# A change to a kernel

A Trainium2 kernel in raw Bass. Each change is traced through the code before it is run; then its result is given, and at the end why.

## The inputs

From the reference program:

~~~python
kernel_name = 'mk_adj_resnorm_d2_adj_r2_9e1e99'
~~~

The reference program's inputs, by name, type and shape:

~~~text
x: float32 [64, 128, 256]
adj: float32 [64, 128, 128]
L0_gnn_Wv: float32 [256, 256]
L0_gnn_bv: float32 [256]
L0_gnn_aw: float32 [512, 1]
L0_gnn_ab: float32 [1]
L0_gnn_Wk: float32 [3, 256, 256]
L0_gnn_bk: float32 [3, 256]
L1_gnn_Wq_w: float32 [256, 256]
L1_gnn_Wq_b: float32 [256]
L1_gnn_Wk_w: float32 [256, 256]
L1_gnn_Wk_b: float32 [256]
L1_gnn_Wv_w: float32 [256, 256]
L1_gnn_Wv_b: float32 [256]
~~~

## The kernel

This version passes the check below. Parts that the changes do not touch are left out, as marked.

~~~python
from contextlib import ExitStack
import concourse.bass as bass
from concourse import mybir
F32 = mybir.dt.float32
F32R = mybir.dt.float32r
BF16 = mybir.dt.bfloat16
ALU = mybir.AluOpType
ACT = mybir.ActivationFunctionType
B, N, D = 64, 128, 256
PG = 2
PAIRS = B // PG
C = D // 128
SLOPE = 0.2
ROW_EPS = 1e-12
LN_EPS = 1e-5
UNROLL = 4
LAGS = 4
W_COLS = 3 * D + 4
Z_COLS = D + 4
V_COLS = D + 2
VS_COLS = V_COLS + N
class Pair:
    def __init__(self, base, shift):
        self.base, self.shift = base, shift
    def exists(self):
        return not isinstance(self.base, int) or 0 <= self.base + self.shift < PAIRS
    def slot(self, ring):
        return (self.base + self.shift if isinstance(self.base, int) else self.shift) % ring
    def index(self):
        return self.base + self.shift
    def count(self, per_pair, extra):
        if isinstance(self.base, int):
            return per_pair * (self.base + self.shift) + extra
        return self.base * per_pair + (per_pair * self.shift + extra)
    def turns(self, ring, extra):
        whole = 16 * (self.shift // ring + extra) if not isinstance(self.base, int) else None
        if whole is None:
            return 16 * ((self.base + self.shift) // ring + extra)
        return self.base * (16 // ring) + whole
    def has(self, before):
        return not isinstance(self.base, int) or self.base + self.shift - before >= 0
def run_steps(engine, step):
    for p in range(UNROLL):
        step([Pair(0, p - lag) for lag in range(LAGS + 1)])
    with engine.Fori(UNROLL, PAIRS, UNROLL) as i:
        for k in range(UNROLL):
            step([Pair(i, k - lag) for lag in range(LAGS + 1)])
    for p in range(PAIRS, PAIRS + LAGS):
        step([Pair(0, p - lag) for lag in range(LAGS + 1)])
def wait(engine, sem, value):
    if not isinstance(value, int) or value > 0:
        engine.wait_ge(sem, value)
def two_layer_graph_kernel(nc, x, xt, adjt, columns, Wv0t, ab, Wk0, bk0, Wq1, Wk1, Wv1t, bv1, out):
    with ExitStack() as ctx:
        def sb(name, shape, dt=F32):
            return ctx.enter_context(nc.sbuf_tensor(name, shape, dt))
        def psum(name, shape):
            return ctx.enter_context(nc.psum_tensor(name, shape, F32))
        def sem(name):
            return ctx.enter_context(nc.semaphore(name))
        w_raw = sb("w_raw", [128, C, W_COLS])
        w_hi, w_lo = (sb(n, [128, C, W_COLS], F32R) for n in ("w_hi", "w_lo"))
        wv0t_raw = sb("wv0t_raw", [128, C, D])
        wq1_raw = sb("wq1_raw", [128, C, D])
        wk1_raw = sb("wk1_raw", [128, C, D])
        v_raw = sb("v_raw", [128, C, V_COLS])
        m_hi, m_lo = (sb(n, [128, C, D], F32R) for n in ("m_hi", "m_lo"))
        cols = sb("cols", [128, C, 5])
        ab_all = sb("ab_all", [128, 1])
        s_const = sb("s_const", [128, 4])
        u_col = sb("u_col", [128, C])
        c_const = sb("c_const", [128, 1])
        bv_all = sb("bv_all", [128, D])
        bias_raw = sb("bias_raw", [128, D])
        bias_rest = sb("bias_rest", [128, D])
        bias_hi, bias_mid, bias_low, bias_parts = (
            sb(n, [128, D], BF16) for n in ("bias_hi", "bias_mid", "bias_low", "bias_parts"))
# ... lines 78 to 81 left out
        xt_in = sb("xt_in", [128, 4, C, PG, N])
# ... lines 83 to 85 left out
        xt_hi, xt_lo = (sb(n, [128, 4, C, PG, N], F32R) for n in ("xt_hi", "xt_lo"))
# ... lines 87 to 100 left out
        gv_hi, gv_lo = (sb(n, [128, PG, C, VS_COLS], F32R) for n in ("gv_hi", "gv_lo"))
# ... lines 102 to 115 left out
        xg = psum("xg", [128, C, PG, N])
        vo = psum("vo", [128, PG, 2 * D])
        spread_n = spread[:, 0:PG * N].rearrange("p (g n) -> p g n", g=PG)
        row_sum = spread[:, PG * N:PG * N + PG]
        small, small1 = z[:, 0], z[:, 1]
        ld_w, ld_cols, ld_m, ld_v, ld_bias = (
            sem(n) for n in ("ld_w", "ld_cols", "ld_m", "ld_v", "ld_bias"))
        consts_set, bias_zero, ident_set = (
            sem(n) for n in ("consts_set", "bias_zero", "ident_set"))
        setup_mm, setup_cols, setup_hi, setup_lo, bias_split = (
            sem(n) for n in ("setup_mm", "setup_cols", "setup_hi", "setup_lo", "bias_split"))
        xt_loaded = [sem(f"xt_loaded{n}") for n in range(4)]
        x_loaded = [sem(f"x_loaded{n}") for n in range(4)]
        adjt_loaded = [sem(f"adjt_loaded{n}") for n in range(4)]
        stored = [sem(f"stored{n}") for n in range(2)]
        xt_hi_set, xt_lo_set = sem("xt_hi_set"), sem("xt_lo_set")
# ... lines 132 to 150 left out
        by_chunk = "(c p) n -> p c n"
        block = ctx.enter_context(nc.Block())
        @block.sync
        def _(sp):
            def load(q):
                if q.has(4):
                    sp.wait_ge(xt_lo_set, q.count(1, -3))
                sp.dma_start(xt_in[:, q.slot(4)], xt[q.index()]).then_inc(xt_loaded[q.slot(4)], 16)
                if q.has(4):
                    sp.wait_ge(y1_set, q.count(1, -3))
                sp.dma_start(x_in[:, q.slot(4)], x[q.index()]).then_inc(x_loaded[q.slot(4)], 16)
                if q.has(4):
                    sp.wait_ge(w_set, q.count(1, -3))
                sp.dma_start(adjt_in[:, q.slot(4)], adjt[q.index()]).then_inc(adjt_loaded[q.slot(4)], 16)
            def store(q):
                sp.wait_ge(y_out_set, q.count(1, 1))
                sp.dma_start(out[q.index()], y_out[:, q.slot(2)]).then_inc(stored[q.slot(2)], 16)
            for n in range(UNROLL + 1):
                load(Pair(0, n))
            with sp.Fori(0, PAIRS - UNROLL - 4, UNROLL) as i:
                for k in range(UNROLL):
                    load(Pair(i, k + UNROLL + 1))
                    store(Pair(i, k))
            for n in range(PAIRS - UNROLL - 4, PAIRS):
                if n + UNROLL + 1 < PAIRS:
                    load(Pair(0, n + UNROLL + 1))
                store(Pair(0, n))
            for n in range(2):
                sp.wait_ge(stored[n], 16 * (PAIRS // 2 + 1))
        @block.gpsimd
        def _(pool):
            nc.gpsimd.memset(bias_raw[:], 0.0).then_inc(bias_zero, 1)
            nc.gpsimd.memset(ident[:], 0.0).then_inc(ident_set, 1)
            nc.gpsimd.memset(ones_col[:], 1.0).then_inc(consts_set, 1)
            nc.gpsimd.memset(ones_bf[:], 1.0).then_inc(consts_set, 1)
            nc.gpsimd.memset(minus_half[:], -0.5).then_inc(consts_set, 1)
            pool.wait_ge(ident_set, 1)
            nc.gpsimd.affine_select(out=ident[:], in_=ident[:], compare_op=ALU.not_equal, fill=1.0, base=0,
                                    pattern=[[-1, 128]], channel_multiplier=1).then_inc(ident_set, 1)
            pool.wait_ge(consts_set, 3)
            pool.wait_ge(ld_v, 32)
            def step(pair):
                q = pair[3]
                if q.exists():
                    pool.wait_ge(x1_set, q.count(1, 1))
                    for g in range(PG):
                        last = nc.gpsimd.tensor_tensor(x1_bv[:, q.slot(2), g], x1[:, g], bv_all[:], ALU.add)
                    last.then_inc(x1_bv_set, 1)
                q = pair[0]
                if q.exists():
                    pool.wait_ge(xt_hi_set, q.count(1, 1))
                    nc.gpsimd.tensor_tensor(xt_lo[:, q.slot(4)], xt_in[:, q.slot(4)],
                                            xt_hi[:, q.slot(4)].bitcast(F32), ALU.subtract).then_inc(xt_lo_set, 1)
                q = pair[1]
                if q.exists():
                    pool.wait_ge(adjt_loaded[q.slot(4)], q.turns(4, 1))
                    pool.wait_ge(e_max_set, q.count(1, 1))
                    nc.gpsimd.tensor_tensor(alpha[:], adjt_in[:, q.slot(4)], e_max[:], ALU.mult).then_inc(alpha_set, 1)
                q = pair[2]
                if q.exists():
                    pool.wait_ge(var1_set, q.count(1, 1))
                    nc.gpsimd.tensor_tensor(rstd1[:], var_eps1[:], minus_half[:], ALU.pow).then_inc(rstd1_set, 1)
                    pool.wait_ge(rstd1_set, q.count(1, 1))
                    nc.gpsimd.tensor_tensor(shift1[:], minus_mean1[:], rstd1[:], ALU.mult).then_inc(shift1_set, 1)
                q = pair[3]
                if q.exists():
                    pool.wait_ge(vs_read, q.count(2, 2))
                    nc.gpsimd.tensor_tensor(w_all[:], adjt_in[:, q.slot(4)], e_score[:], ALU.mult).then_inc(w_set, 1)
                q = pair[4]
                if q.exists():
                    pool.wait_ge(var2_set, q.count(1, 1))
                    nc.gpsimd.tensor_tensor(rstd2[:], var_eps2[:], minus_half[:], ALU.pow).then_inc(rstd2_set, 1)
                q = pair[3]
                if q.exists():
                    pool.wait_ge(wt_hi_set, q.count(1, 1))
                    nc.gpsimd.tensor_tensor(wt_lo[:], w_all[:], wt_hi[:].bitcast(F32), ALU.subtract).then_inc(wt_lo_set, 1)
                q = pair[4]
                if q.exists():
                    pool.wait_ge(rstd2_set, q.count(1, 1))
                    nc.gpsimd.tensor_tensor(shift2[:], minus_mean2[:], rstd2[:], ALU.mult).then_inc(shift2_set, 1)
            run_steps(pool, step)
        @block.scalar
        def _(act):
            act.dma_start(cols[:], columns).then_inc(ld_cols, 16)
            act.dma_start(wv0t_raw[:], Wv0t.rearrange(by_chunk, p=128)).then_inc(ld_cols, 16)
            act.dma_start(ab_all[:], ab.partition_broadcast(128)).then_inc(ld_cols, 16)
            for n in range(3):
                act.dma_start(w_raw[:, :, n * D:(n + 1) * D], Wk0[n].rearrange(by_chunk, p=128)).then_inc(ld_w, 16)
            act.wait_ge(bias_zero, 1)
            for r in (0, 32, 64):
                act.dma_start(bias_raw[r:r + 3, :], bk0).then_inc(ld_bias, 16)
            act.dma_start(wq1_raw[:], Wq1.rearrange(by_chunk, p=128)).then_inc(ld_m, 16)
            act.dma_start(wk1_raw[:], Wk1.rearrange(by_chunk, p=128)).then_inc(ld_m, 16)
            act.dma_start(v_raw[:, :, 0:D], Wv1t.rearrange(by_chunk, p=128)).then_inc(ld_v, 16)
            act.dma_start(bv_all[:], bv1.partition_broadcast(128)).then_inc(ld_v, 16)
            act.wait_ge(ld_w, 48)
            act.wait_ge(setup_cols, 2)
            nc.scalar.copy(w_hi[:], w_raw[:]).then_inc(setup_hi, 1)
            act.wait_ge(setup_mm, 2)
            nc.scalar.copy(m_hi[:], u[:]).then_inc(setup_hi, 1)
            act.wait_ge(setup_cols, 4)
            for g in range(PG):
                nc.scalar.copy(gv_hi[:, g, :, 0:V_COLS], v_raw[:]).then_inc(setup_hi, 1)
            def step(pair):
                q = pair[0]
                if q.exists():
                    act.wait_ge(xt_loaded[q.slot(4)], q.turns(4, 1))
                    nc.scalar.copy(xt_hi[:, q.slot(4)], xt_in[:, q.slot(4)]).then_inc(xt_hi_set, 1)
                q = pair[3]
                if q.exists():
                    act.wait_ge(g_mm, q.count(1, 1))
# ... lines 262 to 269 left out
                        last = nc.scalar.activation(e_slope[:, g], spread_n[:, g], ACT.Exp,
                                                    bias=s_cols[:, g, 2:3], scale=SLOPE)
                    last.then_inc(e_set, 1)
                q = pair[3]
                if q.exists():
                    act.wait_ge(vs_mm, q.count(2, 1))
                    nc.scalar.activation(e_score[:, 0], vo[:, 0, V_COLS:VS_COLS], ACT.Exp)
                    nc.scalar.activation(e_c[:, 0:1], vo[:, 0, D:D + 1], ACT.Exp, bias=c_const[:])
                    nc.scalar.copy(v_hi[:, 0, 0:D], vo[:, 0, 0:D]).then_inc(vs_read, 1)
                    act.wait_ge(vs_mm, q.count(2, 2))
                    nc.scalar.activation(e_score[:, 1], vo[:, 1, V_COLS:VS_COLS], ACT.Exp)
                    nc.scalar.activation(e_c[:, 1:2], vo[:, 1, D:D + 1], ACT.Exp, bias=c_const[:])
                    nc.scalar.copy(v_hi[:, 1, 0:D], vo[:, 1, 0:D]).then_inc(vs_read, 1)
                q = pair[2]
                if q.exists():
# ... lines 285 to 306 left out
                if q.exists():
                    act.wait_ge(z_mm, q.count(2, 2))
                    nc.scalar.copy(z_hi[:, q.slot(2), 1], z[:, 1, 0:D]).then_inc(z_hi_set, 1)
                q = pair[4]
                if q.exists():
                    act.wait_ge(stored[q.slot(2)], q.turns(2, 1))
                    act.wait_ge(shift2_set, q.count(1, 1))
                    for g in range(PG):
# ... lines 315 to 318 left out
                if q.exists():
                    act.wait_ge(u_mm, q.count(1, 1))
                    nc.scalar.copy(u_hi[:], u[:]).then_inc(u_hi_set, 1)
            act.wait_ge(setup_lo, 1)
            run_steps(act, step)
        @block.vector
        def _(dve):
            nc.vector.memset(w_raw[:, :, W_COLS - 1:W_COLS], 0.0).then_inc(stored[0], 16)
            nc.vector.memset(v_raw[:, :, V_COLS - 1:V_COLS], 0.0).then_inc(stored[1], 16)
            nc.vector.memset(v_hi[:, :, D:D + 1].bitcast(F32), 1.0)
            nc.vector.memset(v_hi[:, :, D + 1:D + 2].bitcast(F32), 0.0)
            nc.vector.memset(v_lo[:, :, D:D + 2].bitcast(F32), 0.0)
            nc.vector.memset(s_const[:, 3:4], 0.0).then_inc(setup_cols, 1)
            dve.wait_ge(setup_mm, 1)
            wji = small[:, 0:2 * C].rearrange("p (c n) -> p c n", n=2)
            nc.vector.tensor_copy(w_raw[:, :, 3 * D:3 * D + 2], wji)
            nc.vector.tensor_scalar(w_raw[:, :, 3 * D + 2:3 * D + 3], wji[:, :, 0:1], SLOPE, None,
                                    ALU.mult).then_inc(setup_cols, 1)
            dve.wait_ge(ld_cols, 48)
            nc.vector.tensor_scalar(s_const[:, 0:1], small[:, 8:9], ab_all[:], None, ALU.add)
            nc.vector.tensor_scalar(s_const[:, 2:3], small[:, 8:9], ab_all[:], SLOPE, ALU.add, ALU.mult)
            nc.vector.tensor_copy(s_const[:, 1:2], small[:, 9:10])
            dve.wait_ge(setup_mm, 3)
            nc.vector.tensor_copy(u_col[:], small1[:, 16:16 + C])
            nc.vector.tensor_copy(c_const[:], small1[:, 24:25]).then_inc(setup_cols, 1)
            dve.wait_ge(ld_v, 32)
            nc.vector.tensor_copy(v_raw[:, :, D:D + 1],
                                  small1[:, 20:20 + C].rearrange("p (c n) -> p c n", n=1)).then_inc(setup_cols, 1)
            dve.wait_ge(setup_hi, 1)
            nc.vector.tensor_tensor(w_lo[:], w_raw[:], w_hi[:].bitcast(F32), ALU.subtract).then_inc(setup_lo, 1)
            dve.wait_ge(setup_hi, 2)
            nc.vector.tensor_tensor(m_lo[:], u[:], m_hi[:].bitcast(F32), ALU.subtract).then_inc(setup_lo, 1)
            dve.wait_ge(setup_hi, 2 + PG)
            for g in range(PG):
                nc.vector.tensor_tensor(gv_lo[:, g, :, 0:V_COLS], v_raw[:], gv_hi[:, g, :, 0:V_COLS].bitcast(F32),
                                        ALU.subtract).then_inc(setup_lo, 1)
            dve.wait_ge(ld_bias, 48)
            nc.vector.tensor_copy(bias_hi[:], bias_raw[:]).then_inc(bias_split, 1)
            dve.wait_ge(bias_split, 1)
            nc.vector.tensor_tensor(bias_rest[:], bias_raw[:], bias_hi[:], ALU.subtract).then_inc(bias_split, 1)
            dve.wait_ge(bias_split, 2)
            nc.vector.tensor_copy(bias_mid[:], bias_rest[:]).then_inc(bias_split, 1)
            dve.wait_ge(bias_split, 3)
            nc.vector.tensor_tensor(bias_low[:], bias_rest[:], bias_mid[:], ALU.subtract).then_inc(bias_split, 1)
            dve.wait_ge(bias_split, 4)
            nc.vector.tensor_copy(bias_parts[0:32], bias_hi[0:32]).then_inc(bias_split, 1)
            nc.vector.tensor_copy(bias_parts[32:64], bias_mid[32:64]).then_inc(bias_split, 1)
            nc.vector.tensor_copy(bias_parts[64:128], bias_low[64:128]).then_inc(bias_split, 1)
            def step(pair):
                q = pair[2]
                if q.exists():
                    dve.wait_ge(x1t_hi_set, q.count(1, 1))
                    nc.vector.tensor_tensor(x1t_lo[:], xg[:], x1t_hi[:].bitcast(F32), ALU.subtract).then_inc(x1t_lo_set, 1)
                q = pair[0]
                if q.exists():
                    dve.wait_ge(z_hi_set, q.count(2, 1))
                    nc.vector.tensor_tensor(s_cols[:, 0], z[:, 0, D:Z_COLS], s_const[:], ALU.add)
                    nc.vector.tensor_tensor(z_lo[:, q.slot(2), 0], z[:, 0, 0:D], z_hi[:, q.slot(2), 0].bitcast(F32),
                                            ALU.subtract).then_inc(z_lo_set, 1)
                    dve.wait_ge(z_hi_set, q.count(2, 2))
                    nc.vector.tensor_tensor(s_cols[:, 1], z[:, 1, D:Z_COLS], s_const[:], ALU.add)
                    nc.vector.tensor_tensor(z_lo[:, q.slot(2), 1], z[:, 1, 0:D], z_hi[:, q.slot(2), 1].bitcast(F32),
                                            ALU.subtract).then_inc(z_lo_set, 1)
                q = pair[3]
                if q.exists():
# ... lines 384 to 412 left out
                if q.exists():
                    dve.wait_ge(e_set, q.count(1, 1))
                    nc.vector.tensor_tensor(e_max[:], e_full[:], e_slope[:], ALU.max).then_inc(e_max_set, 1)
                q = pair[1]
                if q.exists():
                    dve.wait_ge(x_loaded[q.slot(4)], q.turns(4, 1))
                    dve.wait_ge(h_mm, q.count(1, 1))
                    nc.vector.scalar_tensor_tensor(out=y1[:], in0=h[:], scalar=0.0, in1=x_in[:, q.slot(4)],
                                                   op0=ALU.max, op1=ALU.add).then_inc(y1_set, 1)
                    dve.wait_ge(y1_set, q.count(1, 1))
                    for g in range(PG):
# ... lines 424 to 427 left out
                if q.exists():
                    dve.wait_ge(row_sum_mm, q.count(1, 1))
                    nc.vector.tensor_scalar(row_sum_eps[:], row_sum, ROW_EPS, None, ALU.add).then_inc(row_sum_set, 1)
                q = pair[1]
                if q.exists():
# ... lines 433 to 463 left out
                if q.exists():
# ... lines 465 to 468 left out
                    nc.vector.tensor_scalar(minus_mean2[:], mean_var2[:, :, 0], -1.0, None, ALU.mult)
                    nc.vector.tensor_scalar(var_eps2[:], mean_var2[:, :, 1], LN_EPS, None, ALU.add).then_inc(var2_set, 1)
                q = pair[2]
                if q.exists():
                    dve.wait_ge(vs_read, q.count(2, 2))
                    nc.vector.tensor_tensor(v_lo[:, 1, 0:D], vo[:, 1, 0:D], v_hi[:, 1, 0:D].bitcast(F32),
                                            ALU.subtract).then_inc(v_lo_set, 1)
                q = pair[0]
                if q.exists():
                    dve.wait_ge(t_hi_set, q.count(1, 1))
                    nc.vector.tensor_tensor(t_lo[:], t_all[:], t_hi[:].bitcast(F32), ALU.subtract).then_inc(t_lo_set, 1)
            run_steps(dve, step)
        @block.tensor
        def _(pe):
            mm = nc.tensor.matmul
            def split_product(to, stationary, moving, start, stop):
                terms = [(s[i], m[j]) for s, m in zip(stationary, moving) for i, j in ((0, 0), (0, 1), (1, 0))]
                for n, (s, m) in enumerate(terms):
                    last = mm(to, s, m, start=start and n == 0, stop=stop and n == len(terms) - 1,
                              skip_group_check=True)
                return last
            pe.wait_ge(ld_cols, 48)
            for c in range(C):
                for o in range(C):
                    last = mm(small[:, 2 * c:2 * c + 2], wv0t_raw[:, o, c * 128:(c + 1) * 128], cols[:, o, 0:2],
                              start=(o == 0), stop=(o == C - 1))
            for o in range(C):
                last = mm(small[:, 8:10], cols[:, o, 2:3].to_broadcast([128, 128]), cols[:, o, 0:2],
                          start=(o == 0), stop=(o == C - 1))
            last.then_inc(setup_mm, 1)
            pe.wait_ge(ld_m, 32)
            for c in range(C):
                for o in range(C):
                    last = mm(u[:, c], wq1_raw[:, o, c * 128:(c + 1) * 128], wk1_raw[:, o, :],
                              start=(o == 0), stop=(o == C - 1))
            last.then_inc(setup_mm, 1)
            for c in range(C):
                for o in range(C):
                    mm(small1[:, 16 + c:17 + c], wk1_raw[:, o, c * 128:(c + 1) * 128], cols[:, o, 3:4],
                       start=(o == 0), stop=(o == C - 1))
                for o in range(C):
                    mm(small1[:, 20 + c:21 + c], wq1_raw[:, o, c * 128:(c + 1) * 128], cols[:, o, 4:5],
                       start=(o == 0), stop=(o == C - 1))
            for o in range(C):
                last = mm(small1[:, 24:25], cols[:, o, 3:4].to_broadcast([128, 128]), cols[:, o, 4:5],
                          start=(o == 0), stop=(o == C - 1))
            last.then_inc(setup_mm, 1)
            pe.wait_ge(ident_set, 2)
            pe.wait_ge(consts_set, 3)
            pe.wait_ge(bias_split, 7)
            pe.wait_ge(setup_lo, 2 + PG)
            def weights(lo, hi):
                return [(w_hi[:, c, lo:hi], w_lo[:, c, lo:hi]) for c in range(C)]
            def xt_of(q, g):
                return [(xt_hi[:, q.slot(4), c, g], xt_lo[:, q.slot(4), c, g]) for c in range(C)]
            def values_and_scores(g):
                split_product(vo[:, g, 0:VS_COLS], [(x1t_hi[:, c, g], x1t_lo[:, c, g]) for c in range(C)],
                              [(gv_hi[:, g, c], gv_lo[:, g, c]) for c in range(C)], True, True).then_inc(vs_mm, 1)
            def step(pair):
                q = pair[1]
                if q.exists():
                    pe.wait_ge(z_lo_set, q.count(2, 2))
                    for g in range(PG):
                        last = nc.tensor.transpose(spread_n[:, g], s_cols[:, g, 1:2].to_broadcast([128, N]), ident[:])
                    last.then_inc(s_spread_mm, 1)
                q = pair[2]
                if q.exists():
                    wait(pe, y1_set, q.count(1, 0))
                    for g in range(PG):
                        mm(h[:, g], ones_bf[:], bias_parts[:], start=g == 0, stop=False, skip_group_check=True)
                        split_product(h[:, g], xt_of(q, g), weights(0, D), False, False)
                    pe.wait_ge(u_lo_set, q.count(1, 1))
                    for g in range(PG):
                        last = split_product(h[:, g], [(t_hi[:, g], t_lo[:, g])], [(u_hi[:, g], u_lo[:, g])], False, g == PG - 1)
                    last.then_inc(h_mm, 1)
                q = pair[3]
                if q.exists():
                    pe.wait_ge(g_lo_set, q.count(1, 1))
                    wait(pe, y2_set, q.count(1, 0))
                    values_and_scores(0)
                q = pair[1]
                if q.exists():
                    pe.wait_ge(alpha_set, q.count(1, 1))
                    for g in range(PG):
                        last = mm(row_sum[:, g:g + 1], alpha[:, g], ones_col[:], start=True, stop=True)
                    last.then_inc(row_sum_mm, 1)
                q = pair[3]
                if q.exists():
                    values_and_scores(1)
                q = pair[0]
                if q.exists():
                    pe.wait_ge(xt_lo_set, q.count(1, 1))
                    split_product(z[:, 0, 0:Z_COLS], xt_of(q, 0), weights(2 * D, W_COLS), True, True).then_inc(z_mm, 1)
                q = pair[1]
                if q.exists():
                    pe.wait_ge(row_inv_set, q.count(1, 1))
                    for g in range(PG):
                        last = nc.tensor.transpose(spread_n[:, g], row_inv[:, g:g + 1].to_broadcast([128, N]), ident[:])
# ... lines 567 to 570 left out
                if q.exists():
                    pe.wait_ge(x1_set, q.count(1, 1))
                    for g in range(PG):
                        for c in range(C):
# ... lines 575 to 580 left out
                if q.exists():
                    pe.wait_ge(t_lo_set, q.count(1, 1))
                    for g in range(PG):
                        last = split_product(u[:, g], [(t_hi[:, g], t_lo[:, g])], [(z_hi[:, q.slot(2), g], z_lo[:, q.slot(2), g])], False, g == PG - 1)
                    last.then_inc(u_mm, 1)
                q = pair[3]
                if q.exists():
                    pe.wait_ge(wt_lo_set, q.count(1, 1))
                    pe.wait_ge(v_lo_set, q.count(2, 2))
                    for g in range(PG):
                        last = split_product(vo[:, g, 0:V_COLS], [(wt_hi[:, g], wt_lo[:, g])],
                                             [(v_hi[:, g], v_lo[:, g])], True, True)
                    last.then_inc(o_mm, 1)
                q = pair[2]
                if q.exists():
                    pe.wait_ge(x1t_lo_set, q.count(1, 1))
                    for c in range(C):
                        last = split_product(
                            xg[:, c], [(m_hi[:, k, c * 128:(c + 1) * 128], m_lo[:, k, c * 128:(c + 1) * 128]) for k in range(C)],
# ... lines 600 to 602 left out
def kernel(**inputs):
# ... lines 604 to 626 left out
    for name, value in arrays.items():
        value = np.ascontiguousarray(value)
        feed[f"in_{name}"] = value
        args.append(nc.dram_tensor(f"in_{name}", value.shape, F32, kind="ExternalInput").ap())
    args.append(nc.dram_tensor("out", (PAIRS, N, PG, D), F32, kind="ExternalOutput").ap())
# ... lines 632 to 635 left out
~~~

## The check

Each version is built for the chip and then run in the instruction-level simulator with its race detector on. The run must end, and the outputs must be finite and agree with the reference within bounds. A version can fail by a data race, a semaphore race, a deadlock, NaN or inf, wrong values, a read of memory that it has not written, or a refusal by the build. The simulator fills memory that was never written with NaN and refuses most reads of bytes that still belong to an earlier tile.

## Change 1, to the kernel above

~~~diff
--- before.py
+++ after.py
@@ -28,6 +28,8 @@
         return (self.base + self.shift if isinstance(self.base, int) else self.shift) % ring
     def index(self):
         return self.base + self.shift
+    def is_first(self):
+        return isinstance(self.base, int) and self.base + self.shift == 0
     def count(self, per_pair, extra):
         if isinstance(self.base, int):
             return per_pair * (self.base + self.shift) + extra
@@ -117,13 +119,14 @@
         vo = psum("vo", [128, PG, 2 * D])
         spread_n = spread[:, 0:PG * N].rearrange("p (g n) -> p g n", g=PG)
         row_sum = spread[:, PG * N:PG * N + PG]
-        small, small1 = z[:, 0], z[:, 1]
-        ld_w, ld_cols, ld_m, ld_v, ld_bias = (
-            sem(n) for n in ("ld_w", "ld_cols", "ld_m", "ld_v", "ld_bias"))
-        consts_set, bias_zero, ident_set = (
-            sem(n) for n in ("consts_set", "bias_zero", "ident_set"))
-        setup_mm, setup_cols, setup_hi, setup_lo, bias_split = (
-            sem(n) for n in ("setup_mm", "setup_cols", "setup_hi", "setup_lo", "bias_split"))
+        s_setup, m_setup, u_setup = xg[:, 0, 0], vo[:, :, 0:D], h[:, 0]
+        ld_w = [sem(f"ld_w{n}") for n in range(3)]
+        ld_cols, ld_ab, ld_m, ld_v, ld_bias = (sem(n) for n in ("ld_cols", "ld_ab", "ld_m", "ld_v", "ld_bias"))
+        consts_set, bias_zero, ident_set = (sem(n) for n in ("consts_set", "bias_zero", "ident_set"))
+        s_setup_mm, m_setup_mm, s_cols_ready, s_const_set, m_cols_ready = (
+            sem(n) for n in ("s_setup_mm", "m_setup_mm", "s_cols_ready", "s_const_set", "m_cols_ready"))
+        w_hi_set, w_lo_set, m_hi_set, m_lo_set, bias_split = (
+            sem(n) for n in ("w_hi_set", "w_lo_set", "m_hi_set", "m_lo_set", "bias_split"))
         xt_loaded = [sem(f"xt_loaded{n}") for n in range(4)]
         x_loaded = [sem(f"x_loaded{n}") for n in range(4)]
         adjt_loaded = [sem(f"adjt_loaded{n}") for n in range(4)]
@@ -152,20 +155,43 @@
         block = ctx.enter_context(nc.Block())
         @block.sync
         def _(sp):
-            def load(q):
+            def load_xt(q):
                 if q.has(4):
                     sp.wait_ge(xt_lo_set, q.count(1, -3))
                 sp.dma_start(xt_in[:, q.slot(4)], xt[q.index()]).then_inc(xt_loaded[q.slot(4)], 16)
+            def load_x(q):
                 if q.has(4):
                     sp.wait_ge(y1_set, q.count(1, -3))
                 sp.dma_start(x_in[:, q.slot(4)], x[q.index()]).then_inc(x_loaded[q.slot(4)], 16)
+            def load_adjt(q):
                 if q.has(4):
                     sp.wait_ge(w_set, q.count(1, -3))
                 sp.dma_start(adjt_in[:, q.slot(4)], adjt[q.index()]).then_inc(adjt_loaded[q.slot(4)], 16)
+            def load(q):
+                load_xt(q)
+                load_x(q)
+                load_adjt(q)
             def store(q):
                 sp.wait_ge(y_out_set, q.count(1, 1))
                 sp.dma_start(out[q.index()], y_out[:, q.slot(2)]).then_inc(stored[q.slot(2)], 16)
-            for n in range(UNROLL + 1):
+            sp.dma_start(wv0t_raw[:], Wv0t.rearrange(by_chunk, p=128)).then_inc(ld_cols, 16)
+            load_xt(Pair(0, 0))
+            sp.dma_start(ab_all[:], ab.partition_broadcast(128)).then_inc(ld_ab, 16)
+            sp.dma_start(w_raw[:, :, D:2 * D], Wk0[1].rearrange(by_chunk, p=128)).then_inc(ld_w[1], 16)
+            load_adjt(Pair(0, 0))
+            sp.dma_start(wq1_raw[:], Wq1.rearrange(by_chunk, p=128)).then_inc(ld_m, 16)
+            sp.dma_start(wk1_raw[:], Wk1.rearrange(by_chunk, p=128)).then_inc(ld_m, 16)
+            sp.dma_start(w_raw[:, :, 0:D], Wk0[0].rearrange(by_chunk, p=128)).then_inc(ld_w[0], 16)
+            load_xt(Pair(0, 1))
+            sp.wait_ge(bias_zero, 1)
+            for r in (0, 32, 64):
+                sp.dma_start(bias_raw[r:r + 3, :], bk0).then_inc(ld_bias, 16)
+            sp.dma_start(v_raw[:, :, 0:D], Wv1t.rearrange(by_chunk, p=128)).then_inc(ld_v, 16)
+            load_x(Pair(0, 0))
+            load_adjt(Pair(0, 1))
+            sp.dma_start(bv_all[:], bv1.partition_broadcast(128)).then_inc(ld_v, 16)
+            load_x(Pair(0, 1))
+            for n in range(2, UNROLL + 1):
                 load(Pair(0, n))
             with sp.Fori(0, PAIRS - UNROLL - 4, UNROLL) as i:
                 for k in range(UNROLL):
@@ -188,10 +214,24 @@
             nc.gpsimd.affine_select(out=ident[:], in_=ident[:], compare_op=ALU.not_equal, fill=1.0, base=0,
                                     pattern=[[-1, 128]], channel_multiplier=1).then_inc(ident_set, 1)
             pool.wait_ge(consts_set, 3)
-            pool.wait_ge(ld_v, 32)
+            def split_biases():
+                pool.wait_ge(ld_bias, 48)
+                nc.gpsimd.tensor_copy(bias_hi[:], bias_raw[:]).then_inc(bias_split, 1)
+                pool.wait_ge(bias_split, 1)
+                nc.gpsimd.tensor_tensor(bias_rest[:], bias_raw[:], bias_hi[:], ALU.subtract).then_inc(bias_split, 1)
+                pool.wait_ge(bias_split, 2)
+                nc.gpsimd.tensor_copy(bias_mid[:], bias_rest[:]).then_inc(bias_split, 1)
+                pool.wait_ge(bias_split, 3)
+                nc.gpsimd.tensor_tensor(bias_low[:], bias_rest[:], bias_mid[:], ALU.subtract).then_inc(bias_split, 1)
+                for n, (part, first, end) in enumerate(((bias_hi, 0, 32), (bias_mid, 32, 64), (bias_low, 64, 128))):
+                    pool.wait_ge(bias_split, 4 + n)
+                    nc.gpsimd.tensor_copy(bias_parts[first:end], part[first:end]).then_inc(bias_split, 1)
+                pool.wait_ge(bias_split, 7)
             def step(pair):
                 q = pair[3]
                 if q.exists():
+                    if q.is_first():
+                        pool.wait_ge(ld_v, 32)
                     pool.wait_ge(x1_set, q.count(1, 1))
                     for g in range(PG):
                         last = nc.gpsimd.tensor_tensor(x1_bv[:, q.slot(2), g], x1[:, g], bv_all[:], ALU.add)
@@ -201,6 +241,8 @@
                     pool.wait_ge(xt_hi_set, q.count(1, 1))
                     nc.gpsimd.tensor_tensor(xt_lo[:, q.slot(4)], xt_in[:, q.slot(4)],
                                             xt_hi[:, q.slot(4)].bitcast(F32), ALU.subtract).then_inc(xt_lo_set, 1)
+                    if q.is_first():
+                        split_biases()
                 q = pair[1]
                 if q.exists():
                     pool.wait_ge(adjt_loaded[q.slot(4)], q.turns(4, 1))
@@ -232,30 +274,29 @@
         @block.scalar
         def _(act):
             act.dma_start(cols[:], columns).then_inc(ld_cols, 16)
-            act.dma_start(wv0t_raw[:], Wv0t.rearrange(by_chunk, p=128)).then_inc(ld_cols, 16)
-            act.dma_start(ab_all[:], ab.partition_broadcast(128)).then_inc(ld_cols, 16)
-            for n in range(3):
-                act.dma_start(w_raw[:, :, n * D:(n + 1) * D], Wk0[n].rearrange(by_chunk, p=128)).then_inc(ld_w, 16)
-            act.wait_ge(bias_zero, 1)
-            for r in (0, 32, 64):
-                act.dma_start(bias_raw[r:r + 3, :], bk0).then_inc(ld_bias, 16)
-            act.dma_start(wq1_raw[:], Wq1.rearrange(by_chunk, p=128)).then_inc(ld_m, 16)
-            act.dma_start(wk1_raw[:], Wk1.rearrange(by_chunk, p=128)).then_inc(ld_m, 16)
-            act.dma_start(v_raw[:, :, 0:D], Wv1t.rearrange(by_chunk, p=128)).then_inc(ld_v, 16)
-            act.dma_start(bv_all[:], bv1.partition_broadcast(128)).then_inc(ld_v, 16)
-            act.wait_ge(ld_w, 48)
-            act.wait_ge(setup_cols, 2)
-            nc.scalar.copy(w_hi[:], w_raw[:]).then_inc(setup_hi, 1)
-            act.wait_ge(setup_mm, 2)
-            nc.scalar.copy(m_hi[:], u[:]).then_inc(setup_hi, 1)
-            act.wait_ge(setup_cols, 4)
-            for g in range(PG):
-                nc.scalar.copy(gv_hi[:, g, :, 0:V_COLS], v_raw[:]).then_inc(setup_hi, 1)
+            act.dma_start(w_raw[:, :, 2 * D:3 * D], Wk0[2].rearrange(by_chunk, p=128)).then_inc(ld_w[2], 16)
+            def split_x(q):
+                act.wait_ge(xt_loaded[q.slot(4)], q.turns(4, 1))
+                nc.scalar.copy(xt_hi[:, q.slot(4)], xt_in[:, q.slot(4)]).then_inc(xt_hi_set, 1)
+            split_x(Pair(0, 0))
+            for n in (2, 1):
+                act.wait_ge(ld_w[n], 16)
+                nc.scalar.copy(w_hi[:, :, n * D:(n + 1) * D], w_raw[:, :, n * D:(n + 1) * D]).then_inc(w_hi_set, 1)
+            act.wait_ge(s_cols_ready, 1)
+            nc.scalar.copy(w_hi[:, :, 3 * D:], w_raw[:, :, 3 * D:]).then_inc(w_hi_set, 1)
+            act.wait_ge(ld_w[0], 16)
+            nc.scalar.copy(w_hi[:, :, 0:D], w_raw[:, :, 0:D]).then_inc(w_hi_set, 1)
+            def split_attention_weights():
+                act.wait_ge(m_setup_mm, 1)
+                nc.scalar.copy(m_hi[:], m_setup).then_inc(m_hi_set, 1)
+                act.wait_ge(m_cols_ready, 1)
+                for g in range(PG):
+                    nc.scalar.copy(gv_hi[:, g, :, 0:V_COLS], v_raw[:]).then_inc(m_hi_set, 1)
             def step(pair):
                 q = pair[0]
                 if q.exists():
-                    act.wait_ge(xt_loaded[q.slot(4)], q.turns(4, 1))
-                    nc.scalar.copy(xt_hi[:, q.slot(4)], xt_in[:, q.slot(4)]).then_inc(xt_hi_set, 1)
+                    if not q.is_first():
+                        split_x(q)
                 q = pair[3]
                 if q.exists():
                     act.wait_ge(g_mm, q.count(1, 1))
@@ -270,6 +311,8 @@
                         last = nc.scalar.activation(e_slope[:, g], spread_n[:, g], ACT.Exp,
                                                     bias=s_cols[:, g, 2:3], scale=SLOPE)
                     last.then_inc(e_set, 1)
+                    if q.is_first():
+                        split_attention_weights()
                 q = pair[3]
                 if q.exists():
                     act.wait_ge(vs_mm, q.count(2, 1))
@@ -319,7 +362,6 @@
                 if q.exists():
                     act.wait_ge(u_mm, q.count(1, 1))
                     nc.scalar.copy(u_hi[:], u[:]).then_inc(u_hi_set, 1)
-            act.wait_ge(setup_lo, 1)
             run_steps(act, step)
         @block.vector
         def _(dve):
@@ -328,42 +370,39 @@
             nc.vector.memset(v_hi[:, :, D:D + 1].bitcast(F32), 1.0)
             nc.vector.memset(v_hi[:, :, D + 1:D + 2].bitcast(F32), 0.0)
             nc.vector.memset(v_lo[:, :, D:D + 2].bitcast(F32), 0.0)
-            nc.vector.memset(s_const[:, 3:4], 0.0).then_inc(setup_cols, 1)
-            dve.wait_ge(setup_mm, 1)
-            wji = small[:, 0:2 * C].rearrange("p (c n) -> p c n", n=2)
+            nc.vector.memset(s_const[:, 3:4], 0.0)
+            def low_w(lo, hi, nth):
+                dve.wait_ge(w_hi_set, nth)
+                nc.vector.tensor_tensor(w_lo[:, :, lo:hi], w_raw[:, :, lo:hi], w_hi[:, :, lo:hi].bitcast(F32),
+                                        ALU.subtract).then_inc(w_lo_set, 1)
+            low_w(2 * D, 3 * D, 1)
+            low_w(D, 2 * D, 2)
+            dve.wait_ge(s_setup_mm, 1)
+            wji = s_setup[:, 0:2 * C].rearrange("p (c n) -> p c n", n=2)
             nc.vector.tensor_copy(w_raw[:, :, 3 * D:3 * D + 2], wji)
             nc.vector.tensor_scalar(w_raw[:, :, 3 * D + 2:3 * D + 3], wji[:, :, 0:1], SLOPE, None,
-                                    ALU.mult).then_inc(setup_cols, 1)
-            dve.wait_ge(ld_cols, 48)
-            nc.vector.tensor_scalar(s_const[:, 0:1], small[:, 8:9], ab_all[:], None, ALU.add)
-            nc.vector.tensor_scalar(s_const[:, 2:3], small[:, 8:9], ab_all[:], SLOPE, ALU.add, ALU.mult)
-            nc.vector.tensor_copy(s_const[:, 1:2], small[:, 9:10])
-            dve.wait_ge(setup_mm, 3)
-            nc.vector.tensor_copy(u_col[:], small1[:, 16:16 + C])
-            nc.vector.tensor_copy(c_const[:], small1[:, 24:25]).then_inc(setup_cols, 1)
-            dve.wait_ge(ld_v, 32)
-            nc.vector.tensor_copy(v_raw[:, :, D:D + 1],
-                                  small1[:, 20:20 + C].rearrange("p (c n) -> p c n", n=1)).then_inc(setup_cols, 1)
-            dve.wait_ge(setup_hi, 1)
-            nc.vector.tensor_tensor(w_lo[:], w_raw[:], w_hi[:].bitcast(F32), ALU.subtract).then_inc(setup_lo, 1)
-            dve.wait_ge(setup_hi, 2)
-            nc.vector.tensor_tensor(m_lo[:], u[:], m_hi[:].bitcast(F32), ALU.subtract).then_inc(setup_lo, 1)
-            dve.wait_ge(setup_hi, 2 + PG)
-            for g in range(PG):
-                nc.vector.tensor_tensor(gv_lo[:, g, :, 0:V_COLS], v_raw[:], gv_hi[:, g, :, 0:V_COLS].bitcast(F32),
-                                        ALU.subtract).then_inc(setup_lo, 1)
-            dve.wait_ge(ld_bias, 48)
-            nc.vector.tensor_copy(bias_hi[:], bias_raw[:]).then_inc(bias_split, 1)
-            dve.wait_ge(bias_split, 1)
-            nc.vector.tensor_tensor(bias_rest[:], bias_raw[:], bias_hi[:], ALU.subtract).then_inc(bias_split, 1)
-            dve.wait_ge(bias_split, 2)
-            nc.vector.tensor_copy(bias_mid[:], bias_rest[:]).then_inc(bias_split, 1)
-            dve.wait_ge(bias_split, 3)
-            nc.vector.tensor_tensor(bias_low[:], bias_rest[:], bias_mid[:], ALU.subtract).then_inc(bias_split, 1)
-            dve.wait_ge(bias_split, 4)
-            nc.vector.tensor_copy(bias_parts[0:32], bias_hi[0:32]).then_inc(bias_split, 1)
-            nc.vector.tensor_copy(bias_parts[32:64], bias_mid[32:64]).then_inc(bias_split, 1)
-            nc.vector.tensor_copy(bias_parts[64:128], bias_low[64:128]).then_inc(bias_split, 1)
+                                    ALU.mult).then_inc(s_cols_ready, 1)
+            dve.wait_ge(ld_ab, 16)
+            nc.vector.tensor_scalar(s_const[:, 0:1], s_setup[:, 8:9], ab_all[:], None, ALU.add)
+            nc.vector.tensor_scalar(s_const[:, 2:3], s_setup[:, 8:9], ab_all[:], SLOPE, ALU.add, ALU.mult)
+            nc.vector.tensor_copy(s_const[:, 1:2], s_setup[:, 9:10]).then_inc(s_const_set, 1)
+            low_w(3 * D, W_COLS, 3)
+            low_w(0, D, 4)
+            dve.wait_ge(s_const_set, 1)
+            def place_attention_columns():
+                dve.wait_ge(ld_v, 32)
+                dve.wait_ge(m_setup_mm, 1)
+                nc.vector.tensor_copy(u_col[:], u_setup[:, 16:16 + C])
+                nc.vector.tensor_copy(c_const[:], u_setup[:, 24:25])
+                nc.vector.tensor_copy(v_raw[:, :, D:D + 1],
+                                      u_setup[:, 20:20 + C].rearrange("p (c n) -> p c n", n=1)).then_inc(m_cols_ready, 1)
+            def low_attention_weights():
+                dve.wait_ge(m_hi_set, 1)
+                nc.vector.tensor_tensor(m_lo[:], m_setup, m_hi[:].bitcast(F32), ALU.subtract).then_inc(m_lo_set, 1)
+                dve.wait_ge(m_hi_set, 1 + PG)
+                for g in range(PG):
+                    nc.vector.tensor_tensor(gv_lo[:, g, :, 0:V_COLS], v_raw[:], gv_hi[:, g, :, 0:V_COLS].bitcast(F32),
+                                            ALU.subtract).then_inc(m_lo_set, 1)
             def step(pair):
                 q = pair[2]
                 if q.exists():
@@ -413,6 +452,8 @@
                 if q.exists():
                     dve.wait_ge(e_set, q.count(1, 1))
                     nc.vector.tensor_tensor(e_max[:], e_full[:], e_slope[:], ALU.max).then_inc(e_max_set, 1)
+                    if q.is_first():
+                        place_attention_columns()
                 q = pair[1]
                 if q.exists():
                     dve.wait_ge(x_loaded[q.slot(4)], q.turns(4, 1))
@@ -477,6 +518,8 @@
                 if q.exists():
                     dve.wait_ge(t_hi_set, q.count(1, 1))
                     nc.vector.tensor_tensor(t_lo[:], t_all[:], t_hi[:].bitcast(F32), ALU.subtract).then_inc(t_lo_set, 1)
+                    if q.is_first():
+                        low_attention_weights()
             run_steps(dve, step)
         @block.tensor
         def _(pe):
@@ -487,36 +530,32 @@
                     last = mm(to, s, m, start=start and n == 0, stop=stop and n == len(terms) - 1,
                               skip_group_check=True)
                 return last
-            pe.wait_ge(ld_cols, 48)
+            pe.wait_ge(ld_cols, 32)
             for c in range(C):
                 for o in range(C):
-                    last = mm(small[:, 2 * c:2 * c + 2], wv0t_raw[:, o, c * 128:(c + 1) * 128], cols[:, o, 0:2],
+                    last = mm(s_setup[:, 2 * c:2 * c + 2], wv0t_raw[:, o, c * 128:(c + 1) * 128], cols[:, o, 0:2],
                               start=(o == 0), stop=(o == C - 1))
             for o in range(C):
-                last = mm(small[:, 8:10], cols[:, o, 2:3].to_broadcast([128, 128]), cols[:, o, 0:2],
+                last = mm(s_setup[:, 8:10], cols[:, o, 2:3].to_broadcast([128, 128]), cols[:, o, 0:2],
                           start=(o == 0), stop=(o == C - 1))
-            last.then_inc(setup_mm, 1)
-            pe.wait_ge(ld_m, 32)
-            for c in range(C):
+            last.then_inc(s_setup_mm, 1)
+            def attention_weights():
+                pe.wait_ge(ld_m, 32)
+                for c in range(C):
+                    for o in range(C):
+                        mm(m_setup[:, c], wq1_raw[:, o, c * 128:(c + 1) * 128], wk1_raw[:, o, :],
+                           start=(o == 0), stop=(o == C - 1))
+                for c in range(C):
+                    for o in range(C):
+                        mm(u_setup[:, 16 + c:17 + c], wk1_raw[:, o, c * 128:(c + 1) * 128], cols[:, o, 3:4],
+                           start=(o == 0), stop=(o == C - 1))
+                    for o in range(C):
+                        mm(u_setup[:, 20 + c:21 + c], wq1_raw[:, o, c * 128:(c + 1) * 128], cols[:, o, 4:5],
+                           start=(o == 0), stop=(o == C - 1))
                 for o in range(C):
-                    last = mm(u[:, c], wq1_raw[:, o, c * 128:(c + 1) * 128], wk1_raw[:, o, :],
+                    last = mm(u_setup[:, 24:25], cols[:, o, 3:4].to_broadcast([128, 128]), cols[:, o, 4:5],
                               start=(o == 0), stop=(o == C - 1))
-            last.then_inc(setup_mm, 1)
-            for c in range(C):
-                for o in range(C):
-                    mm(small1[:, 16 + c:17 + c], wk1_raw[:, o, c * 128:(c + 1) * 128], cols[:, o, 3:4],
-                       start=(o == 0), stop=(o == C - 1))
-                for o in range(C):
-                    mm(small1[:, 20 + c:21 + c], wq1_raw[:, o, c * 128:(c + 1) * 128], cols[:, o, 4:5],
-                       start=(o == 0), stop=(o == C - 1))
-            for o in range(C):
-                last = mm(small1[:, 24:25], cols[:, o, 3:4].to_broadcast([128, 128]), cols[:, o, 4:5],
-                          start=(o == 0), stop=(o == C - 1))
-            last.then_inc(setup_mm, 1)
-            pe.wait_ge(ident_set, 2)
-            pe.wait_ge(consts_set, 3)
-            pe.wait_ge(bias_split, 7)
-            pe.wait_ge(setup_lo, 2 + PG)
+                last.then_inc(m_setup_mm, 1)
             def weights(lo, hi):
                 return [(w_hi[:, c, lo:hi], w_lo[:, c, lo:hi]) for c in range(C)]
             def xt_of(q, g):
@@ -527,12 +566,19 @@
             def step(pair):
                 q = pair[1]
                 if q.exists():
+                    if q.is_first():
+                        pe.wait_ge(ident_set, 2)
+                        pe.wait_ge(consts_set, 3)
                     pe.wait_ge(z_lo_set, q.count(2, 2))
                     for g in range(PG):
                         last = nc.tensor.transpose(spread_n[:, g], s_cols[:, g, 1:2].to_broadcast([128, N]), ident[:])
                     last.then_inc(s_spread_mm, 1)
                 q = pair[2]
                 if q.exists():
+                    if q.is_first():
+                        pe.wait_ge(w_lo_set, 4)
+                        pe.wait_ge(bias_split, 7)
+                        pe.wait_ge(m_cols_ready, 1)
                     wait(pe, y1_set, q.count(1, 0))
                     for g in range(PG):
                         mm(h[:, g], ones_bf[:], bias_parts[:], start=g == 0, stop=False, skip_group_check=True)
@@ -548,6 +594,8 @@
                     values_and_scores(0)
                 q = pair[1]
                 if q.exists():
+                    if q.is_first():
+                        attention_weights()
                     pe.wait_ge(alpha_set, q.count(1, 1))
                     for g in range(PG):
                         last = mm(row_sum[:, g:g + 1], alpha[:, g], ones_col[:], start=True, stop=True)
@@ -557,6 +605,8 @@
                     values_and_scores(1)
                 q = pair[0]
                 if q.exists():
+                    if q.is_first():
+                        pe.wait_ge(w_lo_set, 3)
                     pe.wait_ge(xt_lo_set, q.count(1, 1))
                     split_product(z[:, 0, 0:Z_COLS], xt_of(q, 0), weights(2 * D, W_COLS), True, True).then_inc(z_mm, 1)
                 q = pair[1]
@@ -593,6 +643,8 @@
                     last.then_inc(o_mm, 1)
                 q = pair[2]
                 if q.exists():
+                    if q.is_first():
+                        pe.wait_ge(m_lo_set, 1 + PG)
                     pe.wait_ge(x1t_lo_set, q.count(1, 1))
                     for c in range(C):
                         last = split_product(
~~~

### Trace

1. The hunks, in order.
   - `is_first()` is added to `Pair`.
   - `small`/`small1` (in `z`) become `s_setup` (`xg`), `m_setup` (`vo`, formerly `u`) and `u_setup` (`h`). The setup semaphores are split up.
   - sync: setup loads move here, interleaved with pairs 0 and 1.
   - gpsimd: `split_biases()` is added; the `ld_v` wait moves to the first `pair[3]`.
   - scalar: weights are split by parts; `split_attention_weights()` follows the first `e_set`; the final `setup_lo` wait is gone.
   - vector: `low_w`, `place_attention_columns` after `e_max`, `low_attention_weights` after `t_lo`; the bias split is removed.
   - tensor: `attention_weights()` moves into the step; setup waits become first-pair waits.

2. When is `is_first` true? It needs an int base and sum 0. Prologue trips p=0..3 give it once for lag 0 (p=0), lag 1 (p=1), lag 2 (p=2) and lag 3 (p=3). In the loop the base is a register, so it is false. The tail has p=32..35 and lags to 4, so sums are at least 28. No hook is placed on lag 4. Each hook therefore runs once.

3. Sync loads. Pair 0 and pair 1 each get xt, adjt and x exactly once; `range(2, 5)` loads the rest. Pair 4 waits `xt_lo_set` 1, `y1_set` 1 and `w_set` 1. Every weight load precedes those waits, so pair 0 can finish. The sole earlier wait is `bias_zero`, raised by the first Pool memset. `ld_cols` totals 16 (act) + 16 (sp) = 32, and `pe.wait_ge(ld_cols, 32)` needs all. `ld_m` 32, `ld_v` 32 and `ld_bias` 48 are also full totals; `ld_ab` and each `ld_w[n]` count one load. The Trainium skill's DMA page says only the full count means that all data landed, and every wait uses it.

4. Weight parts. ScalarE raises `w_hi_set` 1 (2D:3D), 2 (D:2D), 3 (3D:), 4 (0:D). VectorE reads them with nth 1, 2, 3, 4 over the same ranges. Could the third stall in a cycle? ScalarE waits `s_cols_ready`, which VectorE raises after parts 1 and 2 and `s_setup_mm`; PE raises that from `ld_cols` alone. Part 4 needs `ld_w[0]` only. No cycle. Column `W_COLS - 1` is memset by VectorE ahead of `s_cols_ready` on that strict FIFO. PE waits `w_lo_set` 3 before z (2D:W_COLS, and D:2D is in too) and 4 before `weights(0, D)`.

5. `s_const`: the memset of column 3 has lost its increment. Its reader is VectorE's `s_cols` addition, after `dve.wait_ge(s_const_set, 1)`, raised by a later instruction on the same FIFO. `ab_all` is covered by `ld_ab` 16. That closes.

6. `s_setup` in `xg`: does PE overwrite it before VectorE has read it? The last read is the `s_const[:, 1:2]` copy, before `low_w(3 * D, W_COLS, 3)`. PE passes `w_lo_set` 3 before the first z product, and writes `xg` again only after `x1_set`, far downstream. Ordered.

7. Bias on Pool. Each instruction waits its predecessor's count: 1, 2, 3, then 4, 5, 6, finally 7. That supplies the semaphore wait between Pool instructions that the Trainium skill's GPSIMD page asks for across cores. Operands are SBUF, with partition ranges 0:32, 32:64, 64:128 matching in and out. The rounding residual is taken from the stored `bias_hi`, so the split remains consistent. PE waits `bias_split` 7 before h. Pool meets no PSUM.

8. A possible deadlock: `low_attention_weights` sits under lag 0 on VectorE, so at its trip 0, and waits `m_hi_set` 1 + PG = 3. ScalarE reaches 3 only after `m_cols_ready`, which comes from `place_attention_columns` on VectorE. Is that earlier or later in VectorE's stream? The lag label above `e_max` is left out. `t_lo` for pair 0 at trip 0 comes from alpha normalised by `row_inv`, a chain that goes back through `row_sum_mm`, `alpha_set` and `e_max_set`. For the before version to get through that, `e_max` of pair 0 must precede this `t_lo` on VectorE. So placement precedes `low_attention_weights`.

9. Running that chain: PE trip 0 makes z; VectorE makes `z_lo` 2; PE trip 1 spreads; ScalarE raises `e_set` 1 and then waits `m_setup_mm`. PE runs `attention_weights()` before waiting `alpha_set`, needing only `ld_m`. VectorE makes `e_max`, raises `e_max_set`, waits `ld_v` and `m_setup_mm`, and raises `m_cols_ready`. ScalarE copies `m_hi` (1) and two `gv_hi` (3). Pool gets `e_max` and raises alpha; PE continues to `row_sum`. ScalarE returns to serve `t_hi`; VectorE then meets `m_hi_set` 3. No circle is found.

10. `m_setup` in `vo`: [128, 2, 256], 1 KiB in each of two banks; each `m_setup[:, c]` matmul stays in one bank. One ScalarE instruction reads two banks, which the Trainium skill's advanced-details page allows on TRN2. VectorE's m_lo read waits `m_hi_set` 1, so the two readers do not collide. PE next writes `vo` at trip 3 in `values_and_scores`, behind `m_lo_set` 3 at trip 2. Ordered.

11. `u_setup` in `h`: sequential small groups, each started and finished before the next, so clearing bits over the bank costs nothing already finished. VectorE's three reads end in `m_cols_ready`; PE's first h write, `start=g == 0`, comes after `pe.wait_ge(m_cols_ready, 1)`. The bank is safe. `u` is no longer a setup bank; its opening matmul is in left-out lines that the diff does not alter.

12. Removed waits. `act.wait_ge(setup_lo, 1)`: ScalarE's PSUM reads now wait on `z_mm` and similar counts, and its `c_const` read follows `m_cols_ready`. PE's `setup_lo` wait is replaced by `w_lo_set` and `m_lo_set` 1 + PG = 3 (one m, two gv), before the first xg product and before any `gv_lo` read. `ident_set` 2 and `consts_set` 3 precede the first transpose and `ones_col`/`ones_bf`. Pool's `ld_v` wait precedes its first `bv_all` read. The constant columns of `v_hi`/`v_lo` precede `w_lo_set` on VectorE.

13. `split_x(Pair(0, 0))` runs once ahead of the steps and trip 0 skips it, so `xt_hi_set` still counts one per pair.

14. Weighing: no fault was found. The riskiest new access is PE reusing `h` after the setup columns, closed by `pe.wait_ge(m_cols_ready, 1)`; the riskiest wait is `m_hi_set` 3, met because placement comes before `t_lo`. The hidden `e_max` label and `u_col` reader leave some residue. The forecast is a pass.

Verdict before the run: it passes the check (chance of passing: 83 in 100).

### Result

The version passed the check.

## Why change 1 passed

A near version failed with a data race:

~~~text
RaceCondition: Serialization hazard (Pool instruction with Q7 core 0 reading SBUF partitions 32-47 then Pool instruction with Q7 core 2 reading SBUF partitions 32-47): the earlier instruction is Pool instruction #18 and engine Pool is only synchronized with Pool instructions through #16 when the current instruction issues; two Q7 cores both reading, or both writing, the same 16 SBUF partitions at the same time can corrupt data and hang the Pool engine (seen on trn2 hardware). Make the Pool engine wait for the earlier instruction's completion before it issues the current one.
Earlier instruction:
[cut]
~~~

From that version to this one:

~~~diff
--- before.py
+++ after.py
@@ -224,8 +224,8 @@
                 pool.wait_ge(bias_split, 3)
                 nc.gpsimd.tensor_tensor(bias_low[:], bias_rest[:], bias_mid[:], ALU.subtract).then_inc(bias_split, 1)
-                pool.wait_ge(bias_split, 4)
-                nc.gpsimd.tensor_copy(bias_parts[0:32], bias_hi[0:32]).then_inc(bias_split, 1)
-                nc.gpsimd.tensor_copy(bias_parts[32:64], bias_mid[32:64]).then_inc(bias_split, 1)
-                nc.gpsimd.tensor_copy(bias_parts[64:128], bias_low[64:128]).then_inc(bias_split, 1)
+                for n, (part, first, end) in enumerate(((bias_hi, 0, 32), (bias_mid, 32, 64), (bias_low, 64, 128))):
+                    pool.wait_ge(bias_split, 4 + n)
+                    nc.gpsimd.tensor_copy(bias_parts[first:end], part[first:end]).then_inc(bias_split, 1)
+                pool.wait_ge(bias_split, 7)
             def step(pair):
                 q = pair[3]
~~~

The change moves the bias split from VectorE to Pool, and there it could most easily break. The three `bias_parts` copies start at partitions 0, 32 and 64. In a Pool instruction the Q7 cores are counted from the operand's start partition, so in the copy of `bias_hi[0:32]` core 0 serves partitions 0-15, and in the copy of `bias_mid[32:64]` core 0 serves 32-47. The full-width `bias_low` subtraction before them has core 2 on 32-47.

The near version waited `bias_split` 4 once and then issued the three copies back to back. Its message names one Pool instruction in which core 0 reads 32-47 and a later one in which core 2 reads 32-47, with Pool synchronized only through #16 when #18 is the earlier one. The earlier is the `bias_mid[32:64]` copy, the only Pool instruction in the code whose operands start at partition 32; #16 is then the `bias_low` subtraction, which the wait of 4 covers, and #17 the `bias_hi[0:32]` copy. The later is a full-width Pool read after the split, and the next one in Pool's stream is the `xt_lo` subtraction of pair 1, which waits only for `xt_hi_set`; the printed part of the message does not name the two.

This version waits `pool.wait_ge(bias_split, 4 + n)` before each copy and `pool.wait_ge(bias_split, 7)` after the last, so every copy has completed before the next Pool instruction issues. The rule comes from the message; the GPSIMD skill page supports the wait, saying consecutive Pool instructions are no barrier between cores.

On a chip. No chip run of this version is shown, and a pass in the simulator leaves that open.

The trace in hindsight. The forecast was right. Step 7 decided it: it recounted the waits 1, 2, 3, then 4, 5, 6 and 7, and tied them to the semaphore wait between Pool instructions. The page it cites gives the hazard as one core reading what another wrote; the near version's message concerns two cores reading the same 16 partitions, which step 7 did not consider, and it did not say what the closing wait of 7 guards. Step 8 inferred the order of `e_max` before `t_lo` from left-out lines, and step 9 leaned on a chain partly left out; the pass settles the doubt about `m_hi_set` 3 and the hidden `u_col` reader for the simulator.

To carry over. When work moves to Pool with operands that start at different partitions, map the Q7 cores from each start and check that a completion wait separates neighbouring instructions, including the one after the last, even where they share only reads.
